# A change to a kernel

A Trainium2 kernel in Tile for eight cores. Each change is traced through the code before it is run; then its result is given, and at the end why.

## The inputs

From the reference program:

~~~python
kernel_name = 'mk_adj_resnorm_d2_adj_r2_981c21'
_drawn_inputs = setup_float32
def setup_float32(seed: int=0):
    np.random.seed(seed)
    _w = jnp.asarray
    def _rec_inputs():
        import jax
        import jax.numpy as jnp
        _gk = jax.random.key(0)
        x = -0.0002928 + 1 * jax.random.normal(jax.random.fold_in(_gk, 1), (4096, 256), jnp.float32)
        _a = jax.random.bernoulli(jax.random.fold_in(_gk, 2), 0.00195312, (4096, 4096))
        _a = jnp.logical_or(_a, jnp.eye(4096, dtype=bool))
        _af = _a.astype(jnp.float32)
        _af = _af * jax.random.uniform(jax.random.fold_in(_gk, 3), (4096, 4096), jnp.float32, 0.05, 1)
        adj = _af
        return (x, adj)
    x, adj = _rec_inputs()
    def _L0_gnn_setup():
        import jax, jax.numpy as jnp
        import numpy as np
        N_NODES = 4096
        DIM = 256
        key = jax.random.key(0)
        k1, k2, k3, k4 = jax.random.split(key, 4)
        x = jax.random.normal(k1, (N_NODES, DIM), dtype=jnp.float32)
        adj = jax.random.uniform(k2, (N_NODES, N_NODES), dtype=jnp.float32)
        bound = 1.0 / np.sqrt(DIM)
        W = jax.random.uniform(k3, (DIM, DIM), minval=-bound, maxval=bound, dtype=jnp.float32)
        b = jax.random.uniform(k4, (DIM,), minval=-bound, maxval=bound, dtype=jnp.float32)
        return {'x': x, 'adj': adj, 'W': W, 'b': b}
    _L0_gnn_all = _L0_gnn_setup()
    _L0_gnn_in = {k: v for k, v in _L0_gnn_all.items() if k in ('W', 'b')}
    del _L0_gnn_all
    def _L1_gnn_setup():
        import jax, jax.numpy as jnp
        import numpy as np
        N = 4096
        D = 256
        key = jax.random.key(0)
        ks = jax.random.split(key, 6)
        s = 1.0 / np.sqrt(D)
        return {'x': jax.random.normal(ks[0], (N, D), jnp.float32), 'spatial_encoding': jax.random.normal(ks[1], (N, N), jnp.float32), 'edge_encoding': jax.random.normal(ks[2], (N, N), jnp.float32), 'Wq': jax.random.normal(ks[3], (D, D), jnp.float32) * s, 'bq': jnp.zeros((D,), jnp.float32), 'Wk': jax.random.normal(ks[4], (D, D), jnp.float32) * s, 'bk': jnp.zeros((D,), jnp.float32), 'Wv': jax.random.normal(ks[5], (D, D), jnp.float32) * s, 'bv': jnp.zeros((D,), jnp.float32)}
    _L1_gnn_all = _L1_gnn_setup()
    _L1_gnn_in = {k: v for k, v in _L1_gnn_all.items() if k in ('Wq', 'bq', 'Wk', 'bk', 'Wv', 'bv')}
    del _L1_gnn_all
    return {'x': x, 'adj': adj, 'L0_gnn_W': _L0_gnn_in['W'], 'L0_gnn_b': _L0_gnn_in['b'], 'L1_gnn_Wq': _L1_gnn_in['Wq'], 'L1_gnn_bq': _L1_gnn_in['bq'], 'L1_gnn_Wk': _L1_gnn_in['Wk'], 'L1_gnn_bk': _L1_gnn_in['bk'], 'L1_gnn_Wv': _L1_gnn_in['Wv'], 'L1_gnn_bv': _L1_gnn_in['bv']}
def setup_float32(seed=0):
    import zlib
    import numpy as np
    out = dict(_drawn_inputs(seed))
    spreads = {'L1_gnn_bq': (0.0, 0.8), 'L1_gnn_bk': (0.0, 0.8), 'L1_gnn_bv': (0.0, 0.1)}
    factors = {}
    for name, (base, spread) in spreads.items():
        noise = np.random.default_rng([zlib.crc32(name.encode()), seed]).standard_normal(out[name].shape)
        drawn = base * np.exp(spread * noise) if base else spread * noise
        out[name] = jnp.asarray(drawn.astype(out[name].dtype))
    for name, factor in factors.items():
        out[name] = (out[name] * factor).astype(out[name].dtype)
    return out
def setup_inputs():
    return {k: jnp.asarray(v).astype(jnp.bfloat16) for k, v in setup_float32(0).items()}
~~~

## The kernel

This version passes the check below.

~~~python
from concourse import bass, mybir
from concourse.masks import make_identity
from concourse.replica_groups import get_cc_xor_peer_info
BF = mybir.dt.bfloat16
F32 = mybir.dt.float32
ACT = mybir.ActivationFunctionType
ALU = mybir.AluOpType
ET = mybir.EngineType
P = 128
N = 4096
D = 256
NC = 16
NB = 4
R = 8
ZLO = 1e-25
ZHI = 1e30
ALL_GOOD = 0x46000000
def input_shard_spec():
    return {}
def exact_max_pass(tc, cst, GX, GV, xs, ident, adj, out, big, accp, fp):
    nc = tc.nc
    xv = xs[:].rearrange("p c e d -> p (c e d)").rearrange("p (c n) -> p c n", c=2)
    xw = xv.rearrange("p c (a r h i e) -> p c h e a r i", a=4, r=R, h=2, i=32, e=2)
    for b in range(NB):
        for c in range(2):
            nc.vector.tensor_copy(
                xw[:, c, b // 2, b % 2],
                GX[b][:, :, c * P:(c + 1) * P].rearrange("p r (a i) -> p a r i", a=4))
    with tc.For_i(0, N, P) as n:
        an = fp.tile([P, N], BF, name="f_an")
        nc.gpsimd.dma_start(out=an[:], in_=adj[bass.ds(n, P), :])
        xt = fp.tile([P, 2, P], BF, name="f_xt")
        nc.vector.tensor_copy(xt[:], xv[:, :, bass.ds(n, P)])
        pq = big.tile([P, 2, P], F32, name="bg")
        for cd in range(2):
            for c in range(2):
                nc.tensor.matmul(pq[:, cd, :], cst["M"][:, c, cd * P:(cd + 1) * P], xt[:, c, :],
                                 start=(c == 0), stop=(c == 1))
        q = fp.tile([P, 2, P], BF, name="f_q")
        for cd in range(2):
            nc.scalar.activation(q[:, cd, :], pq[:, cd, :], ACT.Identity, bias=cst["cq"][:, cd:cd + 1])
        anv = an[:].rearrange("p (a r h i e) -> p r h e a i", a=4, r=R, h=2, i=32, e=2)
        sc = fp.tile([P, NB, R, P], F32, name="f_sc")
        for kb in range(NB):
            for r4 in range(0, R, 4):
                ps = big.tile([P, 4, P], F32, name="bg")
                for c in range(2):
                    nc.tensor.matmul(ps[:], q[:, c, :], GX[kb][:, r4:r4 + 4, c * P:(c + 1) * P],
                                     start=(c == 0), stop=(c == 1))
                for k in range(4):
                    nc.vector.tensor_tensor(
                        sc[:, kb, r4 + k, :].rearrange("p (a i) -> p a i", a=4),
                        ps[:, k, :].rearrange("p (a i) -> p a i", a=4),
                        anv[:, r4 + k, kb // 2, kb % 2], ALU.add)
        m = fp.tile([P, 1], F32, name="f_m")
        nc.vector.tensor_reduce(m[:], sc[:].rearrange("p b r i -> p (b r i)"), mybir.AxisListType.X, ALU.max)
        nc.vector.tensor_scalar(m[:], m[:], -2.0, None, ALU.mult)
        pr = an[:].rearrange("p (t i) -> p t i", i=P)
        nc.scalar.activation(pr, sc[:].rearrange("p b r i -> p (b r) i"), ACT.Exp, scale=2.0, bias=m[:])
        av = accp.tile([P, D + 1], F32, name="acc")
        for kb in range(NB):
            for r4 in range(0, R, 4):
                pp = big.tile([P, 4, P], BF, name="bg")
                for k in range(4):
                    nc.tensor.transpose(pp[:, k, :], pr[:, kb * R + r4 + k, :], ident[:])
                pt = fp.tile([P, 4, P], BF, name="f_pt")
                nc.vector.tensor_copy(pt[:], pp[:])
                for k in range(4):
                    nc.tensor.matmul(av[:], pt[:, k, :], GV[kb][:, r4 + k, 0:D + 1],
                                     start=(kb == 0 and r4 == 0 and k == 0),
                                     stop=(kb == NB - 1 and r4 == 4 and k == 3))
        px = big.tile([P, D], BF, name="bg")
        for c in range(2):
            nc.tensor.transpose(px[:, c * P:(c + 1) * P], xt[:, c, :], ident[:])
        h = fp.tile([P, D], F32, name="f_h")
        nc.vector.tensor_tensor(h[:], px[:], cst["bvb"][:], ALU.add)
        rz = fp.tile([P, 1], F32, name="f_rz")
        nc.vector.reciprocal(rz[:], av[:, D:D + 1])
        nc.vector.scalar_tensor_tensor(h[:], av[:, 0:D], rz[:], h[:], ALU.mult, ALU.add)
        st = fp.tile([P, 6], F32, name="f_st")
        nc.vector.bn_stats(st[:], h[:])
        mv = fp.tile([P, 2], F32, name="f_mv")
        nc.vector.bn_aggr(mv[:], st[:])
        rs = fp.tile([P, 1], F32, name="f_rs")
        nc.vector.tensor_scalar(rs[:], mv[:, 1:2], 1e-5, None, ALU.add)
        nc.gpsimd.tensor_tensor(rs[:], rs[:], cst["mhalf"][:], ALU.pow)
        o = fp.tile([P, D], BF, name="f_o")
        nc.vector.tensor_scalar(o[:], h[:], mv[:, 0:1], rs[:], ALU.subtract, ALU.mult)
        nc.gpsimd.dma_start(out=out[bass.ds(n, P), :], in_=o[:])
def kernel(tc, ins, outs):
    nc = tc.nc
    x, adj = ins["x"], ins["adj"]
    out = outs[0]
    pid = nc.vector.partition_id()
    with (
        tc.sbuf_pool(name="const", bufs=1) as cp,
        tc.sbuf_pool(name="work", bufs=4) as wp,
        tc.sbuf_pool(name="pt", bufs=5) as ptp,
        tc.sbuf_pool(name="fb", bufs=1) as fp,
        tc.psum_pool(name="big", bufs=4) as big,
        tc.psum_pool(name="acc", bufs=2) as acca,
        tc.psum_pool(name="accb", bufs=2) as accb,
    ):
        GX = [cp.tile([P, R, D], BF, name=f"GX{b}") for b in range(NB)]
        GV = [cp.tile([P, R, D + 2], BF, name=f"GV{b}") for b in range(NB)]
        O = [cp.tile([P, R, D], BF, name=f"O{b}") for b in range(NB)]
        F = cp.tile([P, R, 2 * NB], BF, name="F")
        fl = cp.tile([P, 2 * NB], BF, name="fl")
        rz4 = cp.tile([P, NB], F32, name="rz4")
        cst = {}
        with tc.collective(
            replica_groups=[list(range(8))],
            shared_outs=[t[:] for t in GX + GV + O + [F]],
            sems=3 * NB + 1,
        ) as cc, tc.manual_schedule(engines={ET.PE, ET.DVE, ET.Activation, ET.SP, ET.Pool}):
            xs = cp.tile([P, NC, 2, D], BF, name="xs")
            xr = x.rearrange("(a c p e) d -> a p c (e d)", a=4, c=NC, p=32, e=2)
            adr = adj.rearrange("(ai r h p e) (aj n) -> r h aj p e ai n", ai=4, r=R, h=2, p=32, e=2, aj=4)
            adrs = {}
            def my_adj(q):
                if q not in adrs:
                    adrs[q] = adr[bass.ds(q.partition_id(), 1)]
                return adrs[q]
            wl = {}
            ann = {}
            def load_adj(q, h, lo, n):
                t = cp.tile([P, 2, 4, n], BF, name=f"adjn{h}_{lo}")
                for a in range(4):
                    q[a % len(q)].dma_start(out=t[32 * a:32 * a + 32],
                                in_=my_adj(q[a % len(q)])[:, h, a, :, :, :, lo:lo + n].rearrange("o p e a n -> p (o e) a n"))
                ann[h, lo] = t
            def load_x(q, lo, hi):
                s = slice(lo, hi)
                for a in range(4):
                    q.dma_start(out=xs[32 * a:32 * a + 32, s].rearrange("p c e d -> p c (e d)"),
                                in_=xr[a][:, s])
            def load_w(q, k):
                t = cp.tile([P, 2, D], BF, name=k + "_n")
                q.dma_start(out=t[:], in_=ins[k].rearrange("(c p) d -> p c d", p=P))
                wl[k] = t
            sp, act, pool = nc.sync, nc.scalar, nc.gpsimd
            load_x(act, 0, 4)
            load_adj([sp, sp, sp, pool], 0, 0, 256)
            load_adj([sp, pool], 1, 0, 256)
            load_x(pool, 4, 8)
            load_adj([sp], 0, 256, 256)
            ident = cp.tile([P, P], BF, name="ident")
            make_identity(nc, ident[:])
            onesc = cp.tile([P, 1], BF, name="onesc")
            nc.gpsimd.memset(onesc[:], 1.0)
            sel = cp.tile([P, P], BF, name="sel")
            nc.gpsimd.memset(sel[:], 0.0)
            nc.gpsimd.memset(sel[0:1], 1.0)
            mhalf = cp.tile([P, 1], F32, name="mhalf")
            nc.gpsimd.memset(mhalf[:], -0.5)
            cst["mhalf"] = mhalf
            b0 = cp.tile([P, D], BF, name="b0")
            nc.gpsimd.memset(b0[:], 0.0)
            bv = cp.tile([P, D], BF, name="bv")
            nc.gpsimd.memset(bv[:], 0.0)
            bq = cp.tile([P, 2], BF, name="bq")
            load_x(pool, 8, 12)
            load_adj([sp], 0, 512, 256)
            load_x(pool, 12, 16)
            load_adj([sp], 0, 768, 256)
            load_w(sp, "L0_gnn_W")
            load_adj([pool, sp], 1, 256, 256)
            nc.gpsimd.dma_start(out=b0[0:1], in_=ins["L0_gnn_b"].rearrange("(o d) -> o d", o=1))
            load_adj([sp, pool], 1, 512, 256)
            load_w(pool, "L1_gnn_Wv")
            load_w(sp, "L1_gnn_Wq")
            load_w(pool, "L1_gnn_Wk")
            load_adj([sp, pool], 1, 768, 256)
            nc.gpsimd.dma_start(out=bv[0:1], in_=ins["L1_gnn_bv"].rearrange("(o d) -> o d", o=1))
            nc.gpsimd.dma_start(out=bq[:], in_=ins["L1_gnn_bq"].rearrange("(c p) -> p c", p=P))
            warm = cp.tile([P, 512], BF, name="warm")
            nc.vector.memset(warm[:], 0.0)
            pw = big.tile([P, 512], F32, name="bg")
            for _ in range(14):
                nc.tensor.matmul(pw[:], warm[:, 0:P], warm[:], start=True, stop=True)
            wu = cp.tile([P, 1], F32, name="wu")
            nc.scalar.activation(wu[:], warm[:, 0:1], ACT.Exp)
            def transpose_w(name, copy):
                w = wl[name]
                t = cp.tile([P, 2, D], BF, name=name + "_t")
                ps = big.tile([P, 2, D], BF, name="bg")
                for cd in range(2):
                    for cr in range(2):
                        nc.tensor.transpose(ps[:, cd, cr * P:(cr + 1) * P], w[:, cr, cd * P:(cd + 1) * P], ident[:])
                copy(t[:], ps[:])
                return t
            AT = cp.tile([P, NC, NB, P, 2], BF, name="AT")
            AT32 = AT[:].rearrange("p c b i e -> p c b (i e)").bitcast(F32)
            qT = cp.tile([P, 2, NB, P], BF, name="qT")
            x1b = cp.tile([P, NB, D], F32, name="x1b")
            x1s = {}
            def prep_w():
                cst["wt"] = transpose_w("L0_gnn_W", nc.vector.tensor_copy)
            def prep_wv():
                cst["wvt"] = transpose_w("L1_gnn_Wv", nc.scalar.copy)
            def prep_m():
                wq, wk = wl["L1_gnn_Wq"], wl["L1_gnn_Wk"]
                M = cp.tile([P, 2, D], BF, name="M")
                ps = big.tile([P, 2, D], F32, name="bg")
                for cd in range(2):
                    for ce in range(2):
                        nc.tensor.matmul(ps[:, cd, :], wq[:, ce, cd * P:(cd + 1) * P], wk[:, ce, :],
                                         start=(ce == 0), stop=(ce == 1))
                nc.scalar.activation(M[:], ps[:], ACT.Copy, scale=1.0 / 32.0)
                cst["M"] = M
            def prep_c():
                wk = wl["L1_gnn_Wk"]
                cq = cp.tile([P, 2], F32, name="cq")
                ps = big.tile([P, 2], F32, name="bg")
                for cd in range(2):
                    for ce in range(2):
                        nc.tensor.matmul(ps[:, cd:cd + 1], wk[:, ce, cd * P:(cd + 1) * P], bq[:, ce:ce + 1],
                                         start=(ce == 0), stop=(ce == 1))
                nc.scalar.activation(cq[:], ps[:], ACT.Copy, scale=1.0 / 32.0)
                cst["cq"] = cq
            def prep_bv():
                bvb = cp.tile([P, D], F32, name="bvb")
                ps = big.tile([P, D], F32, name="bg")
                nc.tensor.matmul(ps[:], sel[:], bv[:], start=True, stop=True)
                nc.scalar.copy(bvb[:], ps[:])
                cst["bvb"] = bvb
            def bn_stats(h):
                n = h.shape[1]
                sts = [wp.tile([P, 6], F32, name=f"st{k}") for k in range(n)]
                for k in range(n):
                    nc.vector.bn_stats(sts[k][:], h[:, k])
                return sts
            def bn_finish(sts):
                n = len(sts)
                mv = wp.tile([P, n, 2], F32, name="mv")
                rs = wp.tile([P, n], F32, name="rs")
                for k in range(n):
                    nc.vector.bn_aggr(mv[:, k], sts[k][:])
                nc.vector.tensor_scalar(rs[:], mv[:, :, 1], 1e-5, None, ALU.add)
                nc.gpsimd.tensor_tensor(rs[:], rs[:], mhalf[:].to_broadcast([P, n]), ALU.pow)
                return mv, rs
            def layernorm_apply(h, mv, rs, dst, k=0):
                nc.vector.tensor_scalar(dst, h, mv[:, k, 0:1], rs[:, k:k + 1], ALU.subtract, ALU.mult)
            def T(h, lo, n, c0=0, c1=None):
                for c in range(c0, c1 or n // 64, 2):
                    for e in range(2):
                        nc.vector.transpose(
                            out=AT32[:, lo // 64 + c:lo // 64 + c + 2, 2 * h + e, :].rearrange(
                                "p c (a j) -> p a c j", a=4),
                            in_=ann[h, lo][:, e, :, c * 64:c * 64 + 128].bitcast(F32).rearrange(
                                "p a (c j) -> p a c j", j=32))
            agg = {}
            def A(h, lo, hi):
                if lo == 0:
                    agg[h] = [(acca, accb)[h].tile([P, 2, P], F32, name="acc") for _ in range(2)]
                for c in range(lo, hi):
                    for e in range(2):
                        for d in range(2):
                            nc.tensor.matmul(agg[h][d][:], xs[:, c, e, d * P:(d + 1) * P],
                                             AT[:, c, 2 * h:2 * h + 2, :, e],
                                             start=(c == 0 and e == 0), stop=(c == NC - 1 and e == 1))
            def chain(h, psum, tag):
                st = {}
                def s1():
                    at = wp.tile([P, 2, 2, P], BF, name="aggt")
                    nc.scalar.copy(at[:, 0], agg[h][0][:])
                    nc.scalar.copy(at[:, 1], agg[h][1][:])
                    st["at"] = at
                def s2():
                    po = psum.tile([P, 2, D], F32, name=tag)
                    for e in range(2):
                        nc.tensor.matmul(po[:, e], sel[:], b0[:], start=True, stop=False)
                        for c in range(2):
                            nc.tensor.matmul(po[:, e], st["at"][:, c, e], cst["wt"][:, c, :],
                                             start=False, stop=(c == 1))
                    hh = wp.tile([P, 2, D], F32, name="h")
                    nc.vector.scalar_tensor_tensor(
                        hh[:].rearrange("p e d -> p (e d)"), po[:].rearrange("p e d -> p (e d)"), 0.0,
                        xs[:, bass.ds(pid * 2 + h, 1)].rearrange("p o e d -> p (o e d)"), ALU.max, ALU.add)
                    st["h"] = hh
                def s2b():
                    st["sts"] = bn_stats(st["h"])
                def s2c():
                    st["mv"], st["rs"] = bn_finish(st["sts"])
                def s3(e):
                    if e == 0:
                        x1s[h] = cp.tile([P, 2, D], BF, name=f"x1_{h}")
                        st["sx"] = cp.tile([P, 2, D], BF, name=f"sx{h}")
                    layernorm_apply(st["h"][:, e], st["mv"], st["rs"], x1s[h][:, e], e)
                def s4(e):
                    px = psum.tile([P, D], BF, name=tag)
                    for c in range(2):
                        nc.tensor.transpose(px[:, c * P:(c + 1) * P], x1s[h][:, e, c * P:(c + 1) * P], ident[:])
                    nc.scalar.copy(st["sx"][:, e], px[:])
                    exchange(GX[2 * h + e][:], st["sx"][:, e], 2 * h + e)
                def s5(e):
                    if e == 0:
                        st["sv"] = cp.tile([P, 2, D + 2], BF, name=f"sv{h}")
                        nc.gpsimd.memset(st["sv"][:, :, D:], 1.0)
                    pv = psum.tile([P, D], F32, name=tag)
                    for c in range(2):
                        nc.tensor.matmul(pv[:], st["sx"][:, e, c * P:(c + 1) * P], cst["wvt"][:, c, :],
                                         start=(c == 0), stop=(c == 1))
                    nc.scalar.copy(st["sv"][:, e, 0:D], pv[:])
                    exchange(GV[2 * h + e][:], st["sv"][:, e], NB + 2 * h + e)
                def s6():
                    pq = psum.tile([P, 2, 2, P], F32, name=tag)
                    for cd in range(2):
                        for c in range(2):
                            nc.tensor.matmul(pq[:, cd], cst["M"][:, c, cd * P:(cd + 1) * P],
                                             st["sx"][:, :, c * P:(c + 1) * P], start=(c == 0), stop=(c == 1))
                    for cd in range(2):
                        nc.scalar.activation(qT[:, cd, 2 * h:2 * h + 2, :], pq[:, cd], ACT.Identity,
                                             bias=cst["cq"][:, cd:cd + 1])
                return s1, (s2, s2b, s2c), s3, s4, s5, s6
            def exchange(dst, src, sem):
                cc.remote_dma_broadcast_einops(dst, src, remote_sem=cc.sems[sem], repeat="R p f -> S p R f")
                cc.wait_inc(cc.sems[sem], 16, acquire=[dst])
            def to_rank_0(qb, o):
                for arm in tc.SwitchCoreId([ET.Pool, ET.SP]):
                    r = arm.logical % R
                    peers = [get_cc_xor_peer_info(arm.logical - r + k, k, node_id_4=arm.node_id_4) for k in range(R)]
                    peer = peers[r]
                    cc.remote_dma(O[qb][:, r], o[:], remote_sem=cc.sems[2 * NB + qb], pid=peer.peer_pid,
                                  routing_id=peer.peer_routing_id, dma_engine_mask=peer.peer_dma_mask)
                    if r == 0:
                        cc.wait_inc(cc.sems[2 * NB + qb], sum(bin(p.peer_dma_mask).count("1") for p in peers),
                                    acquire=[O[qb][:]])
                        for p in range(0, P, 32):
                            nc.sync.dma_start(out=outr[p // 32, qb // 2, qb % 2], in_=O[qb][p:p + 32])
            def send_flags():
                nc.gpsimd.tensor_scalar(fl[:, 0:NB], rz4[:], 1.0 / ZHI, None, ALU.is_ge)
                nc.gpsimd.tensor_scalar(fl[:, NB:2 * NB], rz4[:], 1.0 / ZLO, None, ALU.is_le)
                exchange(F[:], fl[:], 3 * NB)
            def check_flags():
                cnt = big.tile([1, 2 * R * NB], F32, name="bg")
                nc.tensor.matmul(cnt[:], onesc[:], F[:].rearrange("p r t -> p (r t)"), start=True, stop=True)
                tot = cp.tile([1, 1], F32, name="tot")
                nc.vector.tensor_reduce(tot[:], cnt[:], mybir.AxisListType.X, ALU.add)
                cst["tot"] = tot
            acc = {}
            def attn_steps(q0, nq, blocks, first, last):
                per = 4 // nq
                groups = [(b, r) for b in blocks for r in range(0, R, per)]
                res = []
                for n, (b, r) in enumerate(groups):
                    st = {}
                    def S(b=b, r=r, st=st):
                        ps = big.tile([P, per, nq, P], F32, name="bg")
                        for k in range(per):
                            for c in range(2):
                                nc.tensor.matmul(ps[:, k], GX[b][:, r + k, c * P:(c + 1) * P], qT[:, c, q0:q0 + nq, :],
                                                 start=(c == 0), stop=(c == 1))
                        st["ps"] = ps
                    def E(b=b, r=r, st=st):
                        ps = st["ps"]
                        c0 = r * 2 + b // 2
                        nc.vector.tensor_tensor(ps[:], ps[:], AT[:, c0:c0 + per * 2 - 1:2, q0:q0 + nq, :, b % 2],
                                                ALU.add)
                        pt = ptp.tile([P, per, nq, P], BF, name="pt")
                        nc.scalar.activation(pt[:], ps[:], ACT.Exp, scale=2.0)
                        st["pt"] = pt
                    def V(b=b, r=r, st=st, n=n):
                        if first and n == 0:
                            for q in range(nq):
                                acc[q0 + q] = (acca, accb)[q0 // 2].tile([P, D + 1], F32, name="acc")
                        for k in range(per):
                            for q in range(nq):
                                nc.tensor.matmul(acc[q0 + q][:], st["pt"][:, k, q, :], GV[b][:, r + k, 0:D + 1],
                                                 start=(first and n == 0 and k == 0),
                                                 stop=(last and n == len(groups) - 1 and k == per - 1))
                    res.append((S, E, V))
                return res
            outr = out.rearrange("(a r h p e) d -> a h e p r d", a=4, r=R, h=2, p=32)
            def epilogue(qb):
                h = cp.tile([P, D], F32, name=f"ho{qb}")
                o = cp.tile([P, D], BF, name=f"o{qb}")
                rz = rz4[:, qb:qb + 1]
                rs = cp.tile([P, 1], F32, name=f"rs{qb}")
                st = cp.tile([P, 6], F32, name=f"st{qb}")
                mv = cp.tile([P, 2], F32, name=f"mv{qb}")
                def e1():
                    nc.vector.reciprocal(rz, acc[qb][:, D:D + 1])
                def e2():
                    nc.vector.scalar_tensor_tensor(h[:], acc[qb][:, 0:D], rz, x1b[:, qb, :], ALU.mult, ALU.add)
                def e3():
                    nc.vector.bn_stats(st[:], h[:])
                def e4():
                    nc.vector.bn_aggr(mv[:], st[:])
                def e5(fast=False):
                    nc.vector.tensor_scalar(rs[:], mv[:, 1:2], 1e-5, None, ALU.add)
                    nc.gpsimd.tensor_tensor(rs[:], rs[:], mhalf[:], ALU.pow)
                    if fast:
                        nc.vector.tensor_scalar(o[:, 0:D], h[:], mv[:, 0:1], rs[:], ALU.subtract, ALU.mult)
                    else:
                        nb = cp.tile([P, 1], F32, name=f"nb{qb}")
                        nc.vector.tensor_scalar(nb[:], mv[:, 0:1], -1.0, None, ALU.mult)
                        nc.gpsimd.tensor_tensor(nb[:], nb[:], rs[:], ALU.mult)
                        cst["apply"] = lambda: nc.scalar.activation(o[:, 0:D], h[:], ACT.Identity, scale=rs[:],
                                                                    bias=nb[:])
                def e6():
                    if "apply" in cst:
                        cst.pop("apply")()
                    to_rank_0(qb, o)
                return e1, e2, e3, e4, e5, e6
            c0, c1 = chain(0, big, "bg"), chain(1, accb, "acc")
            T(0, 0, 256)
            T(1, 0, 256)
            T(0, 256, 256)
            T(0, 512, 256)
            T(0, 768, 256)
            A(0, 0, 4)
            A(1, 0, 4)
            A(0, 4, 8)
            A(0, 8, 12)
            A(0, 12, 16)
            c0[0]()
            T(1, 256, 256, 0, 2)
            prep_w()
            T(1, 256, 256, 2, 4)
            A(1, 4, 5)
            T(1, 512, 256, 0, 2)
            for f in c0[1]:
                f()
            T(1, 512, 256, 2, 4)
            A(1, 5, 10)
            prep_wv()
            prep_m()
            c0[2](0)
            c0[2](1)
            c0[3](0)
            c0[3](1)
            prep_c()
            T(1, 768, 256)
            A(1, 10, 12)
            c0[4](0)
            c0[4](1)
            c0[5]()
            prep_bv()
            A(1, 12, 16)
            c1[0]()
            def xb():
                for b in range(NB):
                    nc.gpsimd.tensor_tensor(x1b[:, b, :], x1s[b // 2][:, b % 2], cst["bvb"][:], ALU.add)
            LA = 3
            lo, hi = (0, 1), (2, 3)
            p1 = attn_steps(0, 2, lo, True, False)
            p2 = attn_steps(2, 1, lo, True, False)
            p3 = attn_steps(3, 1, lo, True, False)
            p4 = attn_steps(0, 2, hi, False, True)
            p5 = attn_steps(2, 1, hi, False, True)
            p6 = attn_steps(3, 1, hi, False, True)
            steps = p1 + p2 + p4 + p5 + p3 + p6
            ep = [epilogue(b) for b in range(NB)]
            n4 = len(p1 + p2 + p4) + LA
            n5 = n4 + len(p5)
            pre, mid, post = {}, {}, {}
            def at(d, n, *fs):
                d.setdefault(n, []).extend(fs)
            at(post, 0, c1[1][0], c1[1][1])
            at(post, 1, c1[1][2])
            at(post, 2, lambda: c1[2](0), lambda: c1[2](1))
            at(mid, 5, lambda: c1[3](0), lambda: c1[3](1))
            at(mid, 7, c1[5])
            at(mid, 9, lambda: c1[4](0))
            at(mid, 10, lambda: c1[4](1), xb)
            nE = len(steps) - 1
            for qb, k in ((0, n4), (1, n4 + 2), (2, nE - 2)):
                e = ep[qb]
                at(post, k, e[0])
                at(post, min(k + 1, nE), e[1])
                at(post, min(k + 2, nE), e[2])
                at(post, min(k + 3, nE), e[3], e[4])
                at(pre if k + 5 <= nE else post, min(k + 5, nE), e[5])
            for n in range(len(steps) + LA):
                mm = [steps[n][0]] if n < len(steps) else []
                if n >= LA:
                    mm.insert(0 if n == len(p1) else len(mm), steps[n - LA][2])
                for f in pre.get(n, []) + mm + mid.get(n, []):
                    f()
                if n < len(steps):
                    steps[n][1]()
                for f in post.get(n, []):
                    f()
            ep[3][0]()
            send_flags()
            for f in ep[3][1:4]:
                f()
            ep[3][4](True)
            ep[3][5]()
            check_flags()
        good = nc.values_load(cst["tot"][:].bitcast(mybir.dt.int32))
        with tc.If(good != ALL_GOOD):
            exact_max_pass(tc, cst, GX, GV, xs, ident, adj, out, big, acca, fp)
~~~

## The check

Each version is built for the chip and then run in the instruction-level simulator with its race detector on. The run must end, and the outputs must be finite and agree with the reference within bounds. A version can fail by a data race, a semaphore race, a deadlock, NaN or inf, wrong values, a read of memory that it has not written, or a refusal by the build. The simulator fills memory that was never written with NaN and refuses most reads of bytes that still belong to an earlier tile. Tile gives a tile its slot at its first write; tiles of one tag take their slots in the order in which the code first writes them, while other ready work may be reordered; a deadlock over slots is found when the kernel is built.

## Change 1, to the kernel above

~~~diff
--- before.py
+++ after.py
@@ -12,8 +12,8 @@
 NC = 16
 NB = 4
 R = 8
-ZLO = 1e-25
-ZHI = 1e30
+ZLO = 1e-15
+ZHI = 1e15
 ALL_GOOD = 0x46000000
 def input_shard_spec():
     return {}
@@ -106,12 +106,11 @@
         O = [cp.tile([P, R, D], BF, name=f"O{b}") for b in range(NB)]
         F = cp.tile([P, R, 2 * NB], BF, name="F")
         fl = cp.tile([P, 2 * NB], BF, name="fl")
-        rz4 = cp.tile([P, NB], F32, name="rz4")
         cst = {}
         with tc.collective(
             replica_groups=[list(range(8))],
             shared_outs=[t[:] for t in GX + GV + O + [F]],
-            sems=3 * NB + 1,
+            sems=3 * NB + 2,
         ) as cc, tc.manual_schedule(engines={ET.PE, ET.DVE, ET.Activation, ET.SP, ET.Pool}):
             xs = cp.tile([P, NC, 2, D], BF, name="xs")
             xr = x.rearrange("(a c p e) d -> a p c (e d)", a=4, c=NC, p=32, e=2)
@@ -154,6 +153,8 @@
             mhalf = cp.tile([P, 1], F32, name="mhalf")
             nc.gpsimd.memset(mhalf[:], -0.5)
             cst["mhalf"] = mhalf
+            eps = cp.tile([P, 1], F32, name="eps")
+            nc.gpsimd.memset(eps[:], 1e-5)
             b0 = cp.tile([P, D], BF, name="b0")
             nc.gpsimd.memset(b0[:], 0.0)
             bv = cp.tile([P, D], BF, name="bv")
@@ -178,8 +179,7 @@
             pw = big.tile([P, 512], F32, name="bg")
             for _ in range(14):
                 nc.tensor.matmul(pw[:], warm[:, 0:P], warm[:], start=True, stop=True)
-            wu = cp.tile([P, 1], F32, name="wu")
-            nc.scalar.activation(wu[:], warm[:, 0:1], ACT.Exp)
+            nc.scalar.preload_act_table_set("natural_log_exp_and_others")
             def transpose_w(name, copy):
                 w = wl[name]
                 t = cp.tile([P, 2, D], BF, name=name + "_t")
@@ -230,14 +230,16 @@
                 for k in range(n):
                     nc.vector.bn_stats(sts[k][:], h[:, k])
                 return sts
+            def rsqrt(dst, var, e):
+                nc.scalar.activation(dst, var, ACT.Ln, bias=e)
+                nc.scalar.activation(dst, dst, ACT.Exp, scale=-0.5)
             def bn_finish(sts):
                 n = len(sts)
                 mv = wp.tile([P, n, 2], F32, name="mv")
                 rs = wp.tile([P, n], F32, name="rs")
                 for k in range(n):
                     nc.vector.bn_aggr(mv[:, k], sts[k][:])
-                nc.vector.tensor_scalar(rs[:], mv[:, :, 1], 1e-5, None, ALU.add)
-                nc.gpsimd.tensor_tensor(rs[:], rs[:], mhalf[:].to_broadcast([P, n]), ALU.pow)
+                rsqrt(rs[:], mv[:, :, 1], eps[:])
                 return mv, rs
             def layernorm_apply(h, mv, rs, dst, k=0):
                 nc.vector.tensor_scalar(dst, h, mv[:, k, 0:1], rs[:, k:k + 1], ALU.subtract, ALU.mult)
@@ -322,17 +324,15 @@
                     peers = [get_cc_xor_peer_info(arm.logical - r + k, k, node_id_4=arm.node_id_4) for k in range(R)]
                     peer = peers[r]
                     cc.remote_dma(O[qb][:, r], o[:], remote_sem=cc.sems[2 * NB + qb], pid=peer.peer_pid,
-                                  routing_id=peer.peer_routing_id, dma_engine_mask=peer.peer_dma_mask)
+                                  routing_id=peer.peer_routing_id, dma_engine_mask=peer.peer_dma_mask,
+                                  local_sem=cc.sems[3 * NB + 1])
                     if r == 0:
                         cc.wait_inc(cc.sems[2 * NB + qb], sum(bin(p.peer_dma_mask).count("1") for p in peers),
                                     acquire=[O[qb][:]])
                         for p in range(0, P, 32):
                             nc.sync.dma_start(out=outr[p // 32, qb // 2, qb % 2], in_=O[qb][p:p + 32])
-            def send_flags():
-                nc.gpsimd.tensor_scalar(fl[:, 0:NB], rz4[:], 1.0 / ZHI, None, ALU.is_ge)
-                nc.gpsimd.tensor_scalar(fl[:, NB:2 * NB], rz4[:], 1.0 / ZLO, None, ALU.is_le)
+            def check_flags():
                 exchange(F[:], fl[:], 3 * NB)
-            def check_flags():
                 cnt = big.tile([1, 2 * R * NB], F32, name="bg")
                 nc.tensor.matmul(cnt[:], onesc[:], F[:].rearrange("p r t -> p (r t)"), start=True, stop=True)
                 tot = cp.tile([1, 1], F32, name="tot")
@@ -375,27 +375,28 @@
             def epilogue(qb):
                 h = cp.tile([P, D], F32, name=f"ho{qb}")
                 o = cp.tile([P, D], BF, name=f"o{qb}")
-                rz = rz4[:, qb:qb + 1]
-                rs = cp.tile([P, 1], F32, name=f"rs{qb}")
+                ez, rs = (cp.tile([P, 1], F32, name=f"{k}{qb}") for k in ("ez", "rs"))
                 st = cp.tile([P, 6], F32, name=f"st{qb}")
                 mv = cp.tile([P, 2], F32, name=f"mv{qb}")
                 def e1():
-                    nc.vector.reciprocal(rz, acc[qb][:, D:D + 1])
+                    z = acc[qb][:, D:D + 1]
+                    nc.vector.tensor_scalar(ez[:], z, z, 1e-5, ALU.mult, ALU.mult)
+                    nc.vector.tensor_scalar(fl[:, 2 * qb:2 * qb + 1], z, ZLO, None, ALU.is_ge)
+                    nc.vector.tensor_scalar(fl[:, 2 * qb + 1:2 * qb + 2], z, ZHI, None, ALU.is_le)
                 def e2():
-                    nc.vector.scalar_tensor_tensor(h[:], acc[qb][:, 0:D], rz, x1b[:, qb, :], ALU.mult, ALU.add)
+                    nc.vector.scalar_tensor_tensor(h[:], x1b[:, qb, :], acc[qb][:, D:D + 1], acc[qb][:, 0:D],
+                                                   ALU.mult, ALU.add)
                 def e3():
                     nc.vector.bn_stats(st[:], h[:])
                 def e4():
                     nc.vector.bn_aggr(mv[:], st[:])
                 def e5(fast=False):
-                    nc.vector.tensor_scalar(rs[:], mv[:, 1:2], 1e-5, None, ALU.add)
-                    nc.gpsimd.tensor_tensor(rs[:], rs[:], mhalf[:], ALU.pow)
+                    rsqrt(rs[:], mv[:, 1:2], ez[:])
                     if fast:
                         nc.vector.tensor_scalar(o[:, 0:D], h[:], mv[:, 0:1], rs[:], ALU.subtract, ALU.mult)
                     else:
                         nb = cp.tile([P, 1], F32, name=f"nb{qb}")
-                        nc.vector.tensor_scalar(nb[:], mv[:, 0:1], -1.0, None, ALU.mult)
-                        nc.gpsimd.tensor_tensor(nb[:], nb[:], rs[:], ALU.mult)
+                        nc.vector.tensor_scalar(nb[:], mv[:, 0:1], rs[:], -1.0, ALU.mult, ALU.mult)
                         cst["apply"] = lambda: nc.scalar.activation(o[:, 0:D], h[:], ACT.Identity, scale=rs[:],
                                                                     bias=nb[:])
                 def e6():
@@ -465,12 +466,12 @@
             at(mid, 9, lambda: c1[4](0))
             at(mid, 10, lambda: c1[4](1), xb)
             nE = len(steps) - 1
-            for qb, k in ((0, n4), (1, n4 + 2), (2, nE - 2)):
+            for qb, k in ((0, n4), (1, n4 + 2), (2, nE - 3)):
                 e = ep[qb]
                 at(post, k, e[0])
-                at(post, min(k + 1, nE), e[1])
-                at(post, min(k + 2, nE), e[2])
-                at(post, min(k + 3, nE), e[3], e[4])
+                at(post, k + 1, e[1])
+                at(post, k + 2, e[2])
+                at(post, k + 3, e[3], e[4])
                 at(pre if k + 5 <= nE else post, min(k + 5, nE), e[5])
             for n in range(len(steps) + LA):
                 mm = [steps[n][0]] if n < len(steps) else []
@@ -482,9 +483,7 @@
                     steps[n][1]()
                 for f in post.get(n, []):
                     f()
-            ep[3][0]()
-            send_flags()
-            for f in ep[3][1:4]:
+            for f in (ep[3][1], ep[3][0], ep[3][2], ep[3][3]):
                 f()
             ep[3][4](True)
             ep[3][5]()
~~~

### Trace

1. The diff, in order.
 - `ZLO`, `ZHI` become 1e-15 and 1e15.
 - `rz4` goes; `sems` goes from 13 to 14.
 - `eps` [P,1] F32 is new in `cp`, set by a Pool memset.
 - `wu` and its Exp give way to `preload_act_table_set`.
 - `rsqrt` is two ScalarE activations, used in `bn_finish` and `e5`.
 - `to_rank_0` gets `local_sem=cc.sems[3 * NB + 1]`.
 - `send_flags` goes; `check_flags` now does the `F` exchange.
 - `e1` writes `ez` and two columns of `fl`; `e2` forms h = x1b·z + acc.
 - `nb` is one VectorE instruction.
 - The epilogue for block 2 starts one step earlier and the `min` clamps go; block 3 runs e2, e1, e3, e4.

2. Is the unnormalized epilogue the same function? Before, h = acc/z + x1b and rs = (var + 1e-5)^-0.5. Now `h` = z·(acc/z + x1b), so its mean is multiplied by z and its variance by z². `nc.vector.tensor_scalar(ez[:], z, z, 1e-5, ALU.mult, ALU.mult)` gives 1e-5·z², which is the scaled epsilon. Then exp(-0.5·ln(z²var + z²·1e-5)) is the old rs divided by z, and (h − mean)·rs is unchanged. At the flag limits z² is 1e-30 and 1e30, and ez is 1e-35 and 1e25, all normal fp32. For positive, accepted z the algebra holds.

3. Is the rsqrt accurate enough? The Trainium skill's ScalarE page gives out = func(scale·in + bias), so Ln with `bias=e` adds epsilon and Exp with scale -0.5 halves the log. Its measured Exp error is up to 165 ULP, about 2e-5 relative, below a bf16 step. Ordinary z of thousands gives variances around 1e6 to 1e9, whose logs are near 20; rounding there is about 1e-6. The in-place second activation reads and writes the same [P,1] or [P,2] elements. No wrong value follows from it.

4. Are the operands legal? In `e1`, z is one PSUM tensor input plus a PSUM pointer scalar. In `e2`, in0 is `x1b` in SBUF, the scalar is `acc[qb][:, D:D + 1]` in PSUM, and in1 is `acc[qb][:, 0:D]` in PSUM. The PSUM page allows one tensor input from PSUM and says pointer scalars do not count. All partition starts are 0, so no quadrant mismatch occurs. The `fl` outputs are bf16 at even byte offsets in SBUF. `nb` has one tensor, an F32 pointer scalar and an immediate. Removing the Pool operations leaves no Pool access to PSUM.

5. Are the first writers in place? `eps` is memset before the first `bn_finish`. `fl` has columns 2qb and 2qb+1: block 0 writes 0,1; block 1 writes 2,3; block 2 writes 4,5; block 3 writes 6,7. All eight precede `check_flags`. `mhalf` is still written and still read through `cst["mhalf"]` in the fallback pass. `wu` and `rz4` have no remaining readers. In block 3, e2 before e1 is harmless, because e2 reads z itself and only rsqrt needs `ez`.

6. Does the flag total still match? `F` holds 8 ranks × 8 columns on 128 partitions: 128·64 = 8192 when all flags are 1. 8192 is 2^13, with exponent field 140 and bits 0x46000000, equal to `ALL_GOOD`. The column order is irrelevant to the sum. bf16 ones and F32 accumulation are exact.

7. Does the schedule read accumulators after their last matmul? The lists have 8, 4, 8, 4, 4, 4 steps: 32, so `nE` = 31, `n4` = 23 and the loop runs n = 0..34. p4 ends at step 19 and its V runs at n = 22; block 0 starts post 23, block 1 post 25. p5 ends at step 23, V at n = 26; block 2 starts post 28. p6's last V is n = 34, and block 3 follows the loop. Every finish precedes its read.

8. Can `cst["apply"]` be overwritten? Block 0 sets it in post 26 and pops in pre 28. Block 1 sets it in post 28 and pops in pre 30. Block 2 has k + 5 = 33 > 31, so its e6 is appended to post 31 after e[3], e[4] also at 31. Block 3 takes the fast branch and finds no entry. Each closure meets its own `o`.

9. Do the bank slots change? `acca` and `accb` tile creation is untouched, and `cnt` still takes one "bg" tile with all earlier ones consumed. The first fresh write after `acc[2]` in `accb` is `acc[3]`, in the other slot. The earlier read time for block 2 only shortens the hold. No new slot cycle.

10. Does moving the exchange after `to_rank_0` make ranks wait on each other? Rank 0 waits for `O[3]` at `cc.wait_inc(cc.sems[2 * NB + qb], ...)`; if that holds up its flag send, the others wait for flags. But each other rank has issued its `O[3]` send before its own `exchange(F[:], ...)`, and that send depends on no flag. Rank 0 therefore proceeds and then sends. No cycle.

11. Can the new local semaphore be met by wrong increments? Index 13 is the last of 14; indices 0–7 serve GX and GV, 8–11 serve O, 12 serves F. All four sends raise 13, and no printed line waits on it, so no wait can be satisfied by a mixed count. The lost local wait would matter if a source were rewritten: each `o` is a separate `cp` tile, bufs=1, written once and not after. The fallback writes `f_o` in `fp`. Arrival at rank 0 is still covered by the remote semaphore with `acquire=[O[qb][:]]`. What the collective does with unwaited semaphores at exit is not printed, and the Trainium skill does not say.

12. Does the table preload disturb anything? The skill's ScalarE page names `natural_log_exp_and_others` with both functions, and says a load is placed before each activation that needs one. A differing choice would cost time only. The builder's acceptance of the call is not visible.

13. Weighing: the mathematics, flags, operands and schedule close. The riskiest new access is the remote read of `o` under a local semaphore nobody waits on; the one-time `o = cp.tile(...)` per block closes reuse, and the remote wait closes arrival. The residual risk is a semaphore complaint at teardown. A pass is forecast.

Verdict before the run: it passes the check (chance of passing: 76 in 100).

### Result

The version failed with a semaphore race.

~~~text
concourse.bass_interp.WorkerRaceCondition: Worker process crashed during simulation: 1 (exit code 1), 2 (exit code 1), 4 (exit code 1), 6 (exit code 1), 7 (exit code 1)
Worker 1 raised bass_rust.SemaphoreRace: Pool (I-18803) clears semaphore 114:collective_13_88 from 64 to 0 but is not ordered after these increments of it, which may then land after it:
Pool (I-987) (incremented it to 16)
Pool (I-1862) (incremented it to 32)
Pool (I-2734) (incremented it to 48)
Pool (I-3588) (incremented it to 64)
(The other workers' errors are in this exception's `raised`, and on stderr.)
~~~

## Trying a fix

On worker 1, Pool instruction I-18803 clears semaphore 114, `collective_13_88`, from 64 to 0 while nothing orders it after four Pool increments, to 16, 32, 48 and 64. They match the change's `local_sem=cc.sems[3 * NB + 1]`, index 13: `to_rank_0` runs once for each of four blocks, 16 per send. Both `cc.wait_inc` forms name other indices, 8 to 11 for `O` and the `exchange` slots, so count 13 is never announced and the end of the kernel does not wait for it. A repair can announce the count or do without the semaphore. Separate announcements of 16, 32 and 48 would race with unordered later sends. Each `o` is written once, and the passing call had no `local_sem`; removing it and its slot is the smaller repair. No other printed send names one.

~~~diff
--- before.py
+++ after.py
@@ -111,5 +111,5 @@
             replica_groups=[list(range(8))],
             shared_outs=[t[:] for t in GX + GV + O + [F]],
-            sems=3 * NB + 2,
+            sems=3 * NB + 1,
         ) as cc, tc.manual_schedule(engines={ET.PE, ET.DVE, ET.Activation, ET.SP, ET.Pool}):
             xs = cp.tile([P, NC, 2, D], BF, name="xs")
@@ -325,6 +325,5 @@
                     peer = peers[r]
                     cc.remote_dma(O[qb][:, r], o[:], remote_sem=cc.sems[2 * NB + qb], pid=peer.peer_pid,
-                                  routing_id=peer.peer_routing_id, dma_engine_mask=peer.peer_dma_mask,
-                                  local_sem=cc.sems[3 * NB + 1])
+                                  routing_id=peer.peer_routing_id, dma_engine_mask=peer.peer_dma_mask)
                     if r == 0:
                         cc.wait_inc(cc.sems[2 * NB + qb], sum(bin(p.peer_dma_mask).count("1") for p in peers),
~~~

No send increments index 13 any more, and the remaining 13 semaphores all have announced counts, so this clear has nothing unordered before it. The call is again the one that passed before the change. The new epilogue, the table preload and the later flag exchange stay. The remaining risks are a value error hidden by the race and an unfavourable wait between that exchange and the default completion of the sends; both look small. Chance of passing: 90 in 100.

The patched version passed the check.

The run confirms that without index 13 the check passes, the rest of change 1 kept; the patched version was not run on a chip. This cures the fault by removing the uncounted semaphore, and gives up the explicit `local_sem` of the output sends. The words "would race with unordered later sends" state as fact what no printed run shows: separate announcements are not shown to fail.

## Why change 1 failed

At the end of a Tile kernel, of the counts on a collective's semaphores only the announced ones are waited for, and in this kernel only that wait would put Pool's clear after the increments. The rule comes from the tools; the message applies it. In the kernel before the change the send named no `local_sem`, and `sems=3 * NB + 1` had no index 13 to clear.

On a chip no harm is shown: in the simulated run the clear on worker 1 found 64, every increment in, and no printed line reads this semaphore or rewrites `o` (chip not run).

The trace in hindsight. Step 11 went wrong. It noted that "no printed line waits on it, so no wait can be satisfied by a mixed count", and so tested only one half of a semaphore race. The other half, a clear that is not ordered after the increments, was set aside as "not printed". Comparing index 13 with the other thirteen would have shown it as the only slot raised without a `cc.wait_inc`. Step 13 did name "a semaphore complaint at teardown" as the residual risk, yet ranked it below a pass.

Step 10 supposes that rank 0 may be held up at `cc.wait_inc`; by default that call executes nothing, so there is no hold at that call. Rank 0's later reads of `O[qb]`, the `nc.sync.dma_start` lines, wait for the count; the conclusion of no cycle stands, and the patched version, which keeps this order, ran to its end. Step 3 puts logs "near 20" for variances of 1e6 to 1e9; they run from about 14 to 21, and the size of z there was assumed. The 165 ULP it quotes for Exp was measured on inputs in [1,2) only, and it counts no error for the Ln fit. Step 1 says that the `min` clamps go; three do, and `min(k + 5, nE)` stays, as step 8 uses it. The schedule numbers in steps 7 and 8 recount correctly.

To carry over. For every semaphore that a remote send raises, as its `local_sem` or its `remote_sem`, check that a `wait_inc` announces the whole count raised on it, even if the source is never rewritten. An unannounced count that nothing waits for leaves the final clear unordered.
